# A change to a kernel

A Trainium2 kernel in raw Bass. Each change is traced through the code before it is run; then its result is given, and at the end why.

## The inputs

From the reference program:

~~~python
kernel_name = 'mk_macaron_d2_jaxref_r8_f25a0c'
~~~

The reference program's inputs, by name, type and shape:

~~~text
L0_attn_x: float32 [2, 1024, 128]
L0_attn_A_param: float32 [128]
L0_attn_B_vec: float32 [128]
L0_attn_C_vec: float32 [128]
L0_attn_D_vec: float32 [128]
L0_attn_W_proj: float32 [128, 128]
L0_attn_b_proj: float32 [128]
L0_attn_gamma: float32 [128]
L0_attn_beta: float32 [128]
L0_ffn_router_w: float32 [128, 16]
L0_ffn_router_b: float32 [16]
L0_ffn_gate_up_proj: float32 [16, 128, 256]
L0_ffn_gate_up_bias: float32 [16, 256]
L0_ffn_down_proj: float32 [16, 128, 128]
L0_ffn_down_bias: float32 [16, 128]
L1_attn_Wq: float32 [128, 128]
L1_attn_Wk: float32 [128, 128]
L1_attn_Wv: float32 [128, 128]
L1_attn_Wo: float32 [128, 128]
L1_attn_W_down_kv: float32 [128, 32]
L1_attn_W_up_k: float32 [32, 128]
L1_attn_W_up_v: float32 [32, 128]
L1_ffn_base_w: float32 [128, 128]
L1_ffn_base_b: float32 [128]
L1_ffn_gate_w: float32 [10, 128]
L1_ffn_lora_A: float32 [8, 16, 128]
L1_ffn_lora_B: float32 [8, 128, 16]
~~~

## The kernel

This version passes the check below. Parts that the changes do not touch are left out, as marked.

~~~python
import numpy as np
import concourse.bass as bass
from concourse import mybir
from contextlib import ExitStack
F32 = mybir.dt.float32
F32R = mybir.dt.float32r
ALU = mybir.AluOpType
ACT = mybir.ActivationFunctionType
AX = mybir.AxisListType
D = 128
NB, L = 2, 1024
T = NB * L
CH = 512
NC = T // CH
TPC = CH // 128
# ... lines 16 to 23 left out
H, HD = 16, 8
LAT = 32
G4, HG = 4, 4
KB = L // 128
QC = L // CH
SCALE = float(np.float32(1.0) / (np.sqrt(np.float32(D)) + np.float32(1e-8)))
CLAMP = 1.0e4
# ... lines 31 to 36 stand in the diff
UP_ON_ACT = (6, 24, 28, 38, 47, 59, 60, 70, 76, 86, 87, 92, 96, 104, 108)
BASE = {"in": (-14, -10, 2, 9), "ssm": (20, 34, 50, 66)}
# ... lines 39 to 60 left out
STAGES = {
# ... lines 62 to 69 left out
ONCE = {"ffn1a": {"first": 11, "second": 12}}
ORDERS = {
# ... lines 72 to 94 left out
def build(nc, io):
    ctx = ExitStack()
    with ctx:
        def sb(name, shape, dt=F32):
            return ctx.enter_context(nc.sbuf_tensor(name, shape, dt))
# ... lines 100 to 103 left out
        xn_parts = sb("xn_parts", [D, 2, T], F32R)
        xn_hi, xn_lo = xn_parts[:, 0, :], xn_parts[:, 1, :]
        ident = sb("ident", [128, 128])
        raw_w = sb("raw_w", [128, E0 * 3 * D])
# ... lines 108 to 151 left out
        glu = sb("glu", [128, 2, CH])
        up = sb("up", [128, 2, CH])
# ... lines 154 to 171 left out
        grow = sb("grow", [128, 2, L])
        k_decay = sb("k_decay", [128, 2, KB])
        fix = sb("fix", [128, 128])
        minus_one = sb("minus_one", [1, 128])
        half_one = sb("half_one", [1, 1])
        w0_parts = [w[:].rearrange("p e w d -> p (e w d)").rearrange("p (n i t) -> p n i t", n=3, i=2)
                    for w in (w0_hi, w0_lo)]
        q_stack = [w0_parts[g // 2][:, g % 2] for g in range(G4)]
        k_stack = [w0_parts[0][:, 2], sel0_all[:].rearrange("p e m -> p (e m)").rearrange("p (i t) -> p i t", i=2),
                   w0_parts[1][:, 2], score_all[:].rearrange("p (i t) -> p i t", i=2)]
# ... lines 182 to 194 stand in the diff
            at = CH * (c % QC)
            return score_all[:, at:at + CH], score_all[:, L + at:L + at + CH]
        gen_small = sb("gen_small", [128, 3])
# ... lines 198 to 204 stand in the diff
        flat = raw_w[:, E0 * 3 * D - NP * 2 * CH:]
        gen_s, gen_pt, gen_decays = flat[:, 0:L], flat[:, L:2 * L], flat[:, 2 * L:4 * L - 128]
# ... lines 207 to 213 stand in the diff
        T1, T2, LG, ST = (0, 1), 2, 5, 7
        Z, EW, OUT1 = 6, 3, 4
        G, U, S, O = 0, 1, (2, 3), 4
        SIDE_T1, SIDE_T2, SIDE = 5, 6, 7
        names = """x_loaded0 x_loaded1 x_loaded2 x_loaded3
# ... lines 219 to 228 left out
            z_ready z_copied ew_ready zs_ready zs_hi_ready zs_lo_ready out1_ready fin_ready out_copied
            cast_loaded prep_loaded stack0_loaded stack1_loaded stack2_loaded stack3_loaded
# ... lines 231 to 240 stand in the diff
        block = ctx.enter_context(nc.Block())
        def chunk(c):
            return slice(c * CH, (c + 1) * CH)
# ... lines 244 to 251 left out
        def side(engine, slot, chains, single={}):
# ... lines 253 to 260 left out
        def skewed(phase, engine, ops, once={}):
            stage, order, at = STAGES[phase], ORDERS[phase][engine], ONCE.get(phase, {})
            for step in range(NC + max(stage.values())):
                for name in once:
                    if at[name] == step:
                        once[name]()
                for name in order:
# ... lines 268 to 290 stand in the diff
        LATER = [(w_down[:], "w_down"), (w_up[:], "w_up"),
                 (grow[:], "grow"), (k_decay[:], "k_decay"), (fix[:], "fix")]
        @block.sync
        def _(sp):
            x_rows = io["x"].rearrange("(n p) d -> p n d", p=128)
            sp.dma_start(ident[:], io["ident"]).then_inc(s["ident_loaded"], 16)
# ... lines 297 to 301 left out
            for g in range(4):
                es = slice(per * g, per * (g + 1))
                sp.dma_start(raw[:, es, 0:2, :], io["gate_up"][:, es]).then_inc(s[f"w_loaded{g}"], 16)
                sp.dma_start(raw[:, es, 2, :], io["down"][:, es]).then_inc(s[f"w_loaded{g}"], 16)
            sp.dma_start(raw_s, io["squares"]).then_inc(s["squares_loaded"], 16)
            for dst, name in LATER:
                sp.dma_start(dst, io[name]).then_inc(s["prep_loaded"], 16)
            def stack(g, to, part, slots, at):
                rows = slice(H * HD // G4 * g, H * HD // G4 * (g + 1))
                for slot in slots:
# ... lines 312 to 335 stand in the diff
                sp.dma_start(out_rows[:, TPC * c:TPC * (c + 1), :], x_tok[:, TPC * c:TPC * (c + 1), :])\
                  .then_inc(s["out_stored"], 16)
            sp.wait_ge(s["out_stored"], 16 * NC)
        @block.gpsimd
        def _(pool):
# ... lines 341 to 368 left out
            def ssm_y_z(c):
                b = c % 2
                hi = L - 1 - c * CH % L
# ... lines 372 to 396 left out
            def split_squares(half):
                at = slice(4 * half, 4 * (half + 1))
# ... lines 399 to 401 left out
            def expert_lo(j):
# ... lines 403 to 405 left out
                pool.tensor_tensor(act_lo[:, j % NACT, :], act[:, j % NACT, :], act_hi[:, j % NACT, :].bitcast(F32),
                                   ALU.subtract).then_inc(s["lo_ready"], 1)
# ... lines 408 to 415 left out
            for slot in range(FIRST_SLOT, JOBS):
                side("pool", slot, chains, single)
# ... lines 418 to 427 stand in the diff
            for dst, name in SMALL:
                eng.dma_start(dst, io[name]).then_inc(s["small_loaded"], 16)
            def split_small():
# ... lines 431 to 434 left out
                eng.activation(db_hi[:], raw_db[:], ACT.Copy).then_inc(s["small_hi_ready"], 1)
# ... lines 436 to 523 left out
            def lora_hi(r, c):
# ... lines 525 to 528 left out
                eng.activation(act_hi[:, k % 2, :], act[:, k % 2, :], ACT.Copy).then_inc(s["zs_hi_ready"], 1)
            def keys_values(c):
                eng.wait_ge(s["kv_ready"], c + 1)
                if c >= 2:
                    eng.wait_ge(s["lat_ready"], c - 1)
                eng.activation(kv_f(c), bank[:, attn_banks(c)[1], :], ACT.Copy).then_inc(s["kv_copied"], 1)
# ... lines 535 to 541 stand in the diff
                eng.wait_ge(s["q_decayed"], 2 * c + 2)
                if c == 0:
                    eng.wait_ge(s["proj_ready"], NC)
                for i in range(2):
# ... lines 546 to 551 stand in the diff
                eng.activation(squares(c)[1], bank[:, attn_banks(c)[3], :], ACT.Square).then_inc(s["k_sq_ready"], 1)
            def key_hi(c):
                if c == 0:
                    eng.wait_ge(s["y_ready"], NC)
                for i in range(2):
                    eng.wait_ge(s["k_decayed"], 2 * c + i + 1)
# ... lines 558 to 564 stand in the diff
                keys_values(c)
                query_squares(c)
                query_hi(c)
            def attn_second(c):
                latents(c)
# ... lines 570 to 627 stand in the diff
                        eng.wait_ge(s["gen_neg"], n + 1)
                        eng.activation(gen_s, gen_s, ACT.Exp, bias=tops[:, b, 1:2],
                                       accum_out=tops[:, b, 2:3]).then_inc(s["gen_probs"], 1)
                        eng.wait_ge(s["gen_t"], n + 1)
                        eng.activation(gen_pt, bank[:, 2:4, :].rearrange("p a q -> p (a q)"), ACT.Copy)\
                           .then_inc(s["gen_tc"], 1)
# ... lines 634 to 663 left out
        def _(eng):
# ... lines 665 to 867 left out
            def query_decay(c):
                eng.wait_ge(s["q_ready"], c + 1)
                if c == 0:
                    eng.wait_ge(s["prep_loaded"], 16 * len(LATER))
                for i in range(2):
                    eng.scalar_tensor_tensor(out=q_f[:, i, :], in0=bank[:, attn_banks(c)[0], :], scalar=SCALE,
                                             in1=grow[:, 1 - i, place(c)], op0=ALU.mult, op1=ALU.mult)\
                        .then_inc(s["q_decayed"], 1)
            def query_lo(c):
                if c == 0:
                    eng.wait_ge(s["out1_ready"], NC)
                for i in range(2):
                    eng.wait_ge(s["q_hi_ready"], 2 * c + i + 1)
                    eng.tensor_tensor(q_lo[:, i, place(c)], q_f[:, i, :], q_hi[:, i, place(c)].bitcast(F32),
                                      ALU.subtract).then_inc(s["q_lo_ready"], 1)
            def key_decay(c):
                eng.wait_ge(s["k_sq_ready"], c + 1)
                for i in range(2):
                    eng.tensor_tensor(k_f[:, i, :], bank[:, attn_banks(c)[3], :], grow[:, i, place(c)], ALU.mult)\
                        .then_inc(s["k_decayed"], 1)
            def key_lo(c):
                eng.wait_ge(s["q_ready"], c + 1)
                for i in range(2):
                    eng.wait_ge(s["k_hi_ready"], 2 * c + i + 1)
                    eng.tensor_tensor(xn_parts[:, i, chunk(c)], k_f[:, i, :], k_hi[:, i, place(c)].bitcast(F32),
                                      ALU.subtract).then_inc(s["k_lo_ready"], 1)
            def maxima(c):
                b = c // QC
                eng.wait_ge(s["norms_ready"], c + 1)
                for i in range(2):
                    last = eng.reduce_max(head_max[:, b, i, c % QC:c % QC + 1], bank[:, attn_banks(c)[2 * i], :],
                                          axis=AX.X)
                last.then_inc(s["maxes_ready"], 1)
            def attn_first(c):
                query_decay(c)
                query_lo(c)
            def attn_second(c):
# ... lines 905 to 972 stand in the diff
                    with eng.Fori(0, KB) as qb:
                        eng.tensor_copy(gen_k, k_stack[g][:, 0, :].bitcast(F32))
# ... lines 975 to 981 stand in the diff
                            eng.wait_ge(s["gen_scored"], n + 1)
                            eng.scalar_tensor_tensor(out=gen_s, in0=bank[:, 0:2, :].rearrange("p a q -> p (a q)"),
                                                     scalar=gen_unscale, in1=grow[:, 1, :],
                                                     op0=ALU.mult, op1=ALU.mult).then_inc(s["gen_unscaled"], 1)
# ... lines 986 to 992 left out
                            eng.reduce_max(tops[:, b, 0:1], gen_s, axis=AX.X).then_inc(s["gen_max"], 1)
# ... lines 994 to 997 left out
                            eng.reciprocal(gen_recip, tops[:, b, 2:3]).then_inc(s["gen_recip"], 1)
                            eng.wait_ge(s["gen_recip"], n + 1)
                            eng.tensor_scalar(gen_heads[:, HD * j:HD * (j + 1)], bank[:, 4, 0:HD], gen_recip,
                                              None, ALU.mult).then_inc(s["gen_out"], 1)
                        eng.wait_ge(s["gen_out"], ((G4 * b + g) * KB + qb + 1) * HG)
# ... lines 1003 to 1008 stand in the diff
                    eng.tensor_tensor(xn_lo[:, chunk(c)], bank[:, heads_bank(c), :], xn_hi[:, chunk(c)].bitcast(F32),
                                      ALU.subtract).then_inc(s["ao_lo_ready"], 1)
            def attn_out(b):
                for c in range(QC * b, QC * (b + 1)):
                    eng.wait_ge(s["attn_out"], c + 1)
# ... lines 1014 to 1032 stand in the diff
            eng.memset(sel0_all[:].bitcast(F32), 0.0)
            eng.memset(score_all[:].bitcast(F32), 0.0).then_inc(s["pads_ready"], 1)
# ... lines 1035 to 1054 left out
        def _(pe):
# ... lines 1056 to 1176 left out
            def lora_front(r, c):
                k = (r - 2) * NC + c
                at = chunk(c)
# ... lines 1180 to 1188 left out
            def lora_back(r, c):
                k = (r - 2) * NC + c
                at = chunk(c)
# ... lines 1192 to 1204 left out
            def keys_values(c):
                at, out = chunk(c), bank[:, attn_banks(c)[1], :]
                pe.wait_ge(s["xn_ready"], nth_hi(LN_ATTN, c))
                if c == 0:
# ... lines 1209 to 1226 stand in the diff
                pe.wait_ge(s["lat_copied"], c + 1)
                pe.matmul(bank[:, attn_banks(c)[3], :], w_up[:, 0, :], lat_f(c), start=True, stop=True)\
                  .then_inc(s["k_ready"], 1)
            def values_in(c):
                for t in range(TPC):
                    last = pe.matmul(bank[:, attn_banks(c)[1], 128 * t:128 * (t + 1)],
                                     lat_f(c)[:, 128 * t:128 * (t + 1)], w_up[:, 1, :], start=True, stop=True)
                last.then_inc(s["v_ready"], 1)
# ... lines 1235 to 1240 stand in the diff
            def attn_first(c):
                keys_values(c)
                queries(c)
            def attn_second(c):
                latents(c)
# ... lines 1246 to 1281 stand in the diff
                                j = 2 * hp + a
                                rows = slice(32 * j, 32 * (j + 1))
                                last = pe.matmul(bank[:, 2 * (u % 3) + a, first:end],
# ... lines 1285 to 1325 stand in the diff
                    for j in range(HG):
                        n = (G4 * KB * b + block_of_queries) * HG + j
                        rows = slice(32 * j, 32 * (j + 1))
# ... lines 1329 to 1333 left out
                        for kb in range(KB):
                            last = pe.transpose(bank[:, 2 + kb // 4, 128 * (kb % 4):128 * (kb % 4 + 1)],
                                                gen_s[:, 128 * kb:128 * (kb + 1)], ident[:])
                        last.then_inc(s["gen_t"], 1)
                        pe.wait_ge(s["gen_tc"], n + 1)
                        for kb in range(KB):
# ... lines 1340 to 1350 stand in the diff
                                            ident[:])
                    last.then_inc(s["ao_t_ready"], 1)
            def attn_out(b):
                for c in range(QC * b, QC * (b + 1)):
                    pe.wait_ge(s["ao_lo_ready"], c + 1)
# ... lines 1356 to 1372 stand in the diff
                for b in range(NB):
                    attn_out(b)
# ... lines 1375 to 1395 left out
            def turn_back(c):
# ... lines 1397 to 1399 left out
                for t in range(TPC):
                    at = slice(c * CH + 128 * t, c * CH + 128 * (t + 1))
# ... lines 1402 to 1404 left out
def position_tables():
    t = np.arange(L, dtype=np.float64)
    side = np.array([-1.0, 1.0])
    grow = np.exp(-DECAY * side[:, None] * (t - L // 2))
# ... lines 1409 to 1451 left out
    arrays, io = {}, {}
# ... lines 1453 to 1455 left out
        io[name] = nc.dram_tensor(f"in_{name}", v.shape, mybir.dt.from_np(v.dtype), kind="ExternalInput").ap()
# ... lines 1457 to 1460 left out
~~~

## The check

Each version is built for the chip and then run in the instruction-level simulator with its race detector on. The run must end, and the outputs must be finite and agree with the reference within bounds. A version can fail by a data race, a semaphore race, a deadlock, NaN or inf, wrong values, a read of memory that it has not written, or a refusal by the build. The simulator fills memory that was never written with NaN and refuses most reads of bytes that still belong to an earlier tile.

## Change 1, to the kernel above

~~~diff
--- before.py
+++ after.py
@@ -31,6 +31,7 @@
 DECAY = 0.01 * 0.01
 VW = HD + 1
 NP = 4
+LATE_FIRST, LATE_STEP = 33, 8
 SAFE_BOUND = 40.0
 WQ, WK, WV, WO = 4, 5, 6, 7
 JOBS = 2 * NC * E0
@@ -182,13 +183,20 @@
         q_hi = gelu_parts[:].rearrange("p (i c) t -> p i (c t)", i=2)
         q_lo = act_parts[:, 0:4, :].rearrange("p (i c) t -> p i (c t)", i=2)
         k_hi = early[:].bitcast(F32R)
-        values = raw_w[:, 0:KB * H * VW].rearrange("p (k h v) -> p k h v", k=KB, h=H)
+        values = [v.rearrange("p (k h v) -> p k h v", k=KB, h=H)
+                  for v in (raw_w[:, 0:KB * H * VW], act[:].rearrange("p n t -> p (n t)")[:, 0:KB * H * VW])]
         probs = raw_w[:, E0 * 3 * D - NP * 2 * CH:].rearrange("p (n t) -> p n t", n=NP)
         q_f, k_f = glu_s, up
         def kv_f(c):
             return glu[:, c % 2, :]
         def lat_f(c):
             return tmp[0:LAT, c % 2, :]
+        def raw_of(parts, c):
+            return parts[:, c - QC, :]
+        def late_f(i):
+            return glu[:, i % 2, :]
+        def late(i):
+            return i % 2, QC + i // 2 % QC
         def place(c):
             return slice(c % QC * CH, (c % QC + 1) * CH)
         def squares(c):
@@ -198,7 +206,9 @@
         head_max = sb("head_max", [128, NB, 2, QC])
         tops = sb("tops", [128, NB, 3])
         bound = sb("bound", [1, NB, 2])
-        small_scores = sb("small_scores", [1, NB], mybir.dt.int32)
+        top_bound = sb("top_bound", [1, 1])
+        small_scores = sb("small_scores", [1, 1], mybir.dt.int32)
+        spare1 = sb("spare1", [1, 1])
         minus_c = sb("minus_c", [128, NB])
         out_t = resid
         out_recip = sb("out_recip", [128, TPC, HG])
@@ -207,7 +217,7 @@
         gen_k = act_hi[:, 0:2, :].rearrange("p a t -> p (a t)")
         gen_q = act_hi[:, 2, 0:128]
         gen_v = tmp[:].rearrange("p a t -> p (a t)")[:, 0:KB * HG * VW].rearrange("p (k h v) -> p k h v", k=KB, h=HG)
-        gen_decay = up[:].rearrange("p a t -> p (a t)")
+        gen_decay = glu[:].rearrange("p a t -> p (a t)")
         gen_heads = tmp[:, 1, CH - HG * HD:]
         gen_unscale, gen_recip, gen_spare = gen_small[:, 0:1], gen_small[:, 1:2], gen_small[:, 2:3]
         bank = ctx.enter_context(nc.psum_tensor("bank", [128, 8, CH], F32))
@@ -231,10 +241,8 @@
             kv_ready q_ready q_sq_ready q_decayed k_decayed kv_copied lat_ready lat_copied k_ready v_ready k_sq_ready
             k_hi_ready k_lo_ready v_copied q_hi_ready q_lo_ready norms_ready maxes_ready tops_ready
             tops_row bound_step bound_ready sqrt_ready minus_c_ready flag_ready neg_ready
-            ao_ready ao_t_ready ao_hi_ready ao_lo_ready attn_out""".split()
-        names += [f"{n}{b}" for b in range(NB) for n in
-                  ("scored", "fixed", "exped", "pv_done", "ot_copied", "ot_ready",
-                   "recip_ready", "normed")]
+            q_raw k_raw group_done max_ready ao_ready ao_t_ready ao_hi_ready ao_lo_ready attn_out""".split()
+        names += "scored fixed exped pv_done ot_copied ot_ready recip_ready normed".split()
         names += """gen_staged gen_scored gen_unscaled gen_clipped gen_decayed gen_max gen_neg gen_probs
             gen_t gen_tc gen_pv gen_recip gen_out gen_table""".split()
         s = {n: sem(n) for n in names}
@@ -268,23 +276,22 @@
                     if 0 <= step - stage[name] < NC:
                         ops[name](step - stage[name])
         def attn_banks(c):
-            return ((4, 5, 6, 7), (0, 1, 2, 3), (4, 5, 2, 3), (0, 1, 6, 7))[c]
+            return ((4, 5, 6, 7), (0, 1, 2, 3))[c % QC]
         def heads_bank(c):
             return c
         def out_bank(c):
             return 4 + c
-        def bound_bank(b):
-            return attn_banks(QC * b)[3]
+        BOUND = attn_banks(QC)[3]
         UNITS = G4 * QC * KB * 2
         def unit(u):
             i = u // 2 % KB
-            return u // (4 * KB), u // (2 * KB) % QC, i // 2 + i % 2 * (KB // 2), u % 2
+            return u // (4 * KB) % G4, u // (2 * KB) % QC, i // 2 + i % 2 * (KB // 2), u % 2
         def fixes(u):
             g, qc, kb, hp = unit(u)
             return 2 * (CH // 128) * (u // (2 * KB)) + 2 * (kb % (CH // 128)) + hp + 1
         SLOTS = 4
         def stacks_in(g, b):
-            return 16 * 2 * SLOTS * (QC if g == 0 else 1) * (b + 1)
+            return 16 * 2 * SLOTS * (b + (QC if g == 0 else 1))
         SMALL = [(raw_r[:, 0:E0], "router_w"), (raw_r[:, E0:E0 + E1], "gate_w"),
                  (router_b[:], "router_b"), (raw_db[0:E0, :], "down_bias"), (raw_db[E0:2 * E0, :], "down_bias"),
                  (b_gate[:], "b_gate"), (b_up[:], "b_up"), (vecs[:], "vecs")]
@@ -312,24 +319,29 @@
                     sp.dma_start(to[slot:128:SLOTS, :, at].bitcast(F32), part[rows].bitcast(F32))\
                       .then_inc(s[f"stack{g}_loaded"], 16)
             sp.wait_ge(s["down_done"], JOBS)
-            for b in range(NB):
-                if b >= 1:
-                    sp.wait_ge(s["ao_ready"], b)
-                for c in range(QC * b, QC * (b + 1)):
-                    sp.wait_ge(s["q_hi_ready"], 2 * c + 2)
-                    stack(0, q_stack[0], q_hi[:, :, place(c)], (0, 1), place(c))
-                    sp.wait_ge(s["q_lo_ready"], 2 * c + 2)
-                    stack(0, q_stack[0], q_lo[:, :, place(c)], (2, 3), place(c))
-                    sp.wait_ge(s["k_hi_ready"], 2 * c + 2)
-                    stack(0, k_stack[0], k_hi[:, :, place(c)], (0, 2), place(c))
-                    sp.wait_ge(s["k_lo_ready"], 2 * c + 2)
-                    stack(0, k_stack[0], xn_parts[:, :, chunk(c)], (1, 3), place(c))
-                sp.wait_ge(s["norms_ready"], QC * (b + 1))
-                for g in range(1, G4):
-                    stack(g, q_stack[g], q_hi, (0, 1), slice(0, L))
-                    stack(g, q_stack[g], q_lo, (2, 3), slice(0, L))
-                    stack(g, k_stack[g], k_hi, (0, 2), slice(0, L))
-                    stack(g, k_stack[g], xn_parts[:, :, L * b:L * (b + 1)], (1, 3), slice(0, L))
+            for c in range(QC):
+                sp.wait_ge(s["q_hi_ready"], 2 * c + 2)
+                stack(0, q_stack[0], q_hi[:, :, place(c)], (0, 1), place(c))
+                sp.wait_ge(s["q_lo_ready"], 2 * c + 2)
+                stack(0, q_stack[0], q_lo[:, :, place(c)], (2, 3), place(c))
+                sp.wait_ge(s["k_hi_ready"], 2 * c + 2)
+                stack(0, k_stack[0], k_hi[:, :, place(c)], (0, 2), place(c))
+                sp.wait_ge(s["k_lo_ready"], 2 * c + 2)
+                stack(0, k_stack[0], xn_parts[:, :, chunk(c)], (1, 3), place(c))
+            def whole_stack(g, b):
+                stack(g, q_stack[g], q_hi, (0, 1), slice(0, L))
+                stack(g, q_stack[g], q_lo, (2, 3), slice(0, L))
+                stack(g, k_stack[g], k_hi, (0, 2), slice(0, L))
+                stack(g, k_stack[g], xn_parts[:, :, L * b:L * (b + 1)], (1, 3), slice(0, L))
+            for g in range(1, G4):
+                if g == G4 - 1:
+                    sp.wait_ge(s["norms_ready"], NC)
+                whole_stack(g, 0)
+            for name in ("q_hi_ready", "q_lo_ready", "k_hi_ready", "k_lo_ready"):
+                sp.wait_ge(s[name], 2 * NC)
+            for g in range(G4):
+                sp.wait_ge(s["group_done"], g + 1)
+                whole_stack(g, 1)
             out_rows = io["out"].rearrange("(n p) d -> p n d", p=128)
             for c in range(NC):
                 sp.wait_ge(s["out_copied"], c + 1)
@@ -418,10 +430,19 @@
                 if slot >= 0:
                     expert_lo(slot)
             skewed("ffn1a", "pool", {"norm": lambda c: norm(LN_FFN1A, c), "b_norm": lambda c: norm(LN_ATTN, c)})
-            for b in range(NB):
-                pool.wait_ge(s["bound_ready"], b + 1)
-                pool.tensor_tensor(bound[:, b, 1:2], bound[:, b, 0:1], half_one[:], ALU.pow)\
-                    .then_inc(s["sqrt_ready"], 1)
+            pool.wait_ge(s["bound_ready"], 1)
+            pool.tensor_tensor(bound[:, :, 1], bound[:, :, 0], half_one[:, :].to_broadcast([1, NB]), ALU.pow)\
+                .then_inc(s["sqrt_ready"], 1)
+            def late_hi(i):
+                side, c = late(i)
+                part, whole, done = ((q_hi, "q_decayed", "q_hi_ready") if i < 2 * QC else
+                                     (k_hi, "k_decayed", "k_hi_ready"))
+                pool.wait_ge(s[whole], 2 * c + side + 1)
+                pool.tensor_scalar(part[:, side, place(c)], late_f(i), 1.0, None, ALU.mult).then_inc(s[done], 1)
+            for g in range(G4):
+                pool.wait_ge(s[f"stack{g}_loaded"], stacks_in(g, 0))
+            for i in range(4 * QC):
+                late_hi(i)
             skewed("ffn1b", "pool", {"norm": lambda c: norm(LN_FFN1B, c)})
         @block.scalar
         def _(eng):
@@ -535,7 +556,9 @@
             def query_squares(c):
                 if c >= 2:
                     eng.wait_ge(s["norms_ready"], c - 1)
-                eng.wait_ge(s["q_decayed"], 2 * c + 2)
+                    eng.wait_ge(s["q_ready"], c + 1)
+                else:
+                    eng.wait_ge(s["q_decayed"], 2 * c + 2)
                 eng.activation(squares(c)[0], bank[:, attn_banks(c)[0], :], ACT.Square, scale=SCALE)\
                    .then_inc(s["q_sq_ready"], 1)
             def query_hi(c):
@@ -546,6 +569,8 @@
                     eng.activation(q_hi[:, i, place(c)], q_f[:, i, :], ACT.Copy).then_inc(s["q_hi_ready"], 1)
             def latents(c):
                 eng.wait_ge(s["lat_ready"], c + 1)
+                if c >= 2:
+                    eng.wait_ge(s["v_ready"], c - 1)
                 eng.activation(lat_f(c), bank[0:LAT, attn_banks(c)[2], :], ACT.Copy).then_inc(s["lat_copied"], 1)
             def key_squares(c):
                 eng.wait_ge(s["k_ready"], c + 1)
@@ -558,7 +583,7 @@
                     eng.activation(k_hi[:, i, place(c)], k_f[:, i, :], ACT.Copy).then_inc(s["k_hi_ready"], 1)
             def values_out(c):
                 eng.wait_ge(s["v_ready"], c + 1)
-                eng.activation(values[:, TPC * (c % QC):TPC * (c % QC + 1), :, 0:HD],
+                eng.activation(values[c // QC][:, TPC * (c % QC):TPC * (c % QC + 1), :, 0:HD],
                                bank[:, attn_banks(c)[1], :].rearrange("p (t h d) -> p t h d", t=TPC, h=H), ACT.Copy)\
                    .then_inc(s["v_copied"], 1)
             def attn_first(c):
@@ -570,58 +595,56 @@
                 key_squares(c)
                 key_hi(c)
                 values_out(c)
-            def attn_pair(c, d):
-                keys_values(c)
-                query_squares(c)
-                latents(c)
-                query_hi(c)
-                keys_values(d)
-                key_squares(c)
-                key_hi(c)
-                query_squares(d)
-                latents(d)
-                query_hi(d)
-                values_out(c)
-                key_squares(d)
-                key_hi(d)
-                values_out(d)
-            def attn_fast(b):
-                for u in range(UNITS):
+            def attn_rest():
+                attn_first(1)
+                latents(1)
+                keys_values(2)
+                key_squares(1)
+                key_hi(1)
+                values_out(1)
+                query_squares(2)
+                latents(2)
+                keys_values(3)
+                key_squares(2)
+                values_out(2)
+                query_squares(3)
+                latents(3)
+                key_squares(3)
+                values_out(3)
+            def attn_fast():
+                for u in range(NB * UNITS):
                     g, qc, kb, hp = unit(u)
+                    b = u // UNITS
                     if kb // (CH // 128) == qc:
-                        eng.wait_ge(s[f"fixed{b}"], fixes(u))
+                        eng.wait_ge(s["fixed"], fixes(u))
                     else:
-                        eng.wait_ge(s[f"scored{b}"], u + 1)
+                        eng.wait_ge(s["scored"], u + 1)
                     if u >= NP:
-                        eng.wait_ge(s[f"pv_done{b}"], (u - NP) // 2 + 1)
+                        eng.wait_ge(s["pv_done"], (u - NP) // 2 + 1)
                     pair = bank[:, 2 * (u % 3):2 * (u % 3) + 2, :].rearrange("p a q -> p (a q)")
                     eng.activation(probs[:, u % NP, :], pair, ACT.Exp, bias=minus_c[:, b:b + 1])\
-                       .then_inc(s[f"exped{b}"], 1)
+                       .then_inc(s["exped"], 1)
             def attn_heads(b):
                 for c in range(QC * b, QC * (b + 1)):
                     eng.wait_ge(s["ao_t_ready"], c + 1)
                     eng.activation(xn_hi[:, chunk(c)], bank[:, heads_bank(c), :], ACT.Copy)\
                        .then_inc(s["ao_hi_ready"], 1)
             def attention():
-                attn_first(1)
-                attn_second(1)
-                for b in range(NB):
-                    if b >= 1:
-                        attn_pair(QC * b, QC * b + 1)
-                    eng.wait_ge(s["neg_ready"], b + 1)
-                    eng.activation(minus_c[:, b:b + 1], bank[:, bound_bank(b), 0:1], ACT.Copy)\
-                       .then_inc(s["minus_c_ready"], 1)
-                    eng.wait_ge(s["minus_c_ready"], b + 1)
-                    eng.wait_ge(s["flag_ready"], b + 1)
-                    fast = eng.value_load(small_scores[0:1, b:b + 1], min_val=0, max_val=1)
-                    with eng.If(fast):
-                        attn_fast(b)
-                    with eng.Else():
+                attn_rest()
+                eng.wait_ge(s["neg_ready"], 1)
+                eng.activation(minus_c[:], bank[:, BOUND, 0:NB], ACT.Copy).then_inc(s["minus_c_ready"], 1)
+                eng.wait_ge(s["minus_c_ready"], 1)
+                eng.wait_ge(s["flag_ready"], 1)
+                fast = eng.value_load(small_scores[0:1, 0:1], min_val=0, max_val=1)
+                with eng.If(fast):
+                    attn_fast()
+                with eng.Else():
+                    eng.dma_start(gen_decays, io["decay"]).then_inc(s["gen_table"], 16)
+                    for b in range(NB):
                         attn_general(b)
                 for b in range(NB):
                     attn_heads(b)
             def attn_general(b):
-                eng.dma_start(gen_decays, io["decay"]).then_inc(s["gen_table"], 16)
                 with eng.Fori(0, G4 * KB) as block_of_queries:
                     for j in range(HG):
                         n = (G4 * KB * b + block_of_queries) * HG + j
@@ -905,68 +928,104 @@
                 key_decay(c)
                 key_lo(c)
                 maxima(c)
-            def attn_pair(c, d):
-                query_decay(c)
-                query_lo(c)
-                key_decay(c)
-                key_lo(c)
-                query_decay(d)
-                query_lo(d)
-                maxima(c)
-                key_decay(d)
-                key_lo(d)
-                maxima(d)
-            def attn_bound(b):
-                eng.wait_ge(s["maxes_ready"], QC * (b + 1))
-                eng.tensor_reduce(tops[:, b, 0:2], head_max[:, b], axis=AX.X, op=ALU.max)\
-                    .then_inc(s["bound_step"], 1)
-                eng.wait_ge(s["bound_step"], b + 1)
-                eng.tensor_tensor(tops[:, b, 2:3], tops[:, b, 0:1], tops[:, b, 1:2], ALU.mult)\
+            def query_raw(c):
+                eng.wait_ge(s["q_ready"], c + 1)
+                eng.tensor_copy(raw_of(q_f, c), bank[:, attn_banks(c)[0], :]).then_inc(s["q_raw"], 1)
+            def key_raw(c):
+                eng.wait_ge(s["k_ready"], c + 1)
+                eng.tensor_copy(raw_of(k_f, c), bank[:, attn_banks(c)[3], :]).then_inc(s["k_raw"], 1)
+            def attn_rest():
+                query_decay(1)
+                query_lo(1)
+                key_decay(1)
+                key_lo(1)
+                query_raw(2)
+                maxima(1)
+                key_raw(2)
+                query_raw(3)
+                maxima(2)
+                key_raw(3)
+                maxima(3)
+            def late_decay(i):
+                side, c = late(i)
+                if i == 0:
+                    eng.wait_ge(s["lat_ready"], NC)
+                if i < 2 * QC:
+                    eng.scalar_tensor_tensor(out=late_f(i), in0=raw_of(q_f, c), scalar=SCALE,
+                                             in1=grow[:, 1 - side, place(c)], op0=ALU.mult, op1=ALU.mult)\
+                        .then_inc(s["q_decayed"], 1)
+                else:
+                    eng.tensor_tensor(late_f(i), raw_of(k_f, c), grow[:, side, place(c)], ALU.mult)\
+                        .then_inc(s["k_decayed"], 1)
+            def late_lo(i):
+                side, c = late(i)
+                if i == 0:
+                    for g in range(G4):
+                        eng.wait_ge(s[f"stack{g}_loaded"], stacks_in(g, 0))
+                if i < 2 * QC:
+                    hi, lo, ready, done = q_hi, q_lo[:, side, place(c)], "q_hi_ready", "q_lo_ready"
+                else:
+                    hi, lo, ready, done = k_hi, xn_parts[:, side, chunk(c)], "k_hi_ready", "k_lo_ready"
+                eng.wait_ge(s[ready], 2 * c + side + 1)
+                eng.tensor_tensor(lo, late_f(i), hi[:, side, place(c)].bitcast(F32), ALU.subtract)\
+                    .then_inc(s[done], 1)
+            def attn_bound():
+                eng.wait_ge(s["maxes_ready"], NC)
+                eng.tensor_reduce(tops[:, :, 0:2], head_max[:], axis=AX.X, op=ALU.max).then_inc(s["bound_step"], 1)
+                eng.wait_ge(s["bound_step"], 1)
+                eng.tensor_tensor(tops[:, :, 2:3], tops[:, :, 0:1], tops[:, :, 1:2], ALU.mult)\
                     .then_inc(s["tops_ready"], 1)
-                eng.wait_ge(s["tops_row"], b + 1)
-                eng.reduce_max(bound[:, b, 0:1], bank[0:1, bound_bank(b), 0:128], axis=AX.X)\
-                    .then_inc(s["bound_ready"], 1)
-                eng.wait_ge(s["bound_ready"], b + 1)
-                eng.tensor_scalar(small_scores[:, b:b + 1], bound[:, b, 0:1], SAFE_BOUND ** 2, None, ALU.is_le)\
+                eng.wait_ge(s["tops_row"], 1)
+                eng.reduce_max(bound[:, :, 0], bank[0:1, BOUND, 0:NB * 128].rearrange("p (b t) -> p b t", b=NB),
+                               axis=AX.X).then_inc(s["bound_ready"], 1)
+                eng.reduce_max(top_bound[:], bank[0:1, BOUND, 0:NB * 128], axis=AX.X).then_inc(s["max_ready"], 1)
+                eng.wait_ge(s["max_ready"], 1)
+                eng.tensor_scalar(small_scores[:], top_bound[:], SAFE_BOUND ** 2, None, ALU.is_le)\
                     .then_inc(s["flag_ready"], 1)
-                eng.wait_ge(s["flag_ready"], b + 1)
-            def attn_fast(b):
+                eng.wait_ge(s["flag_ready"], 1)
+            def attn_fast():
                 def take_out(n):
-                    g, qc = n // QC, n % QC
                     o = 6 + n % 2
-                    eng.wait_ge(s[f"pv_done{b}"], KB * (n + 1))
+                    eng.wait_ge(s["pv_done"], KB * (n + 1))
                     if n >= 2:
-                        eng.wait_ge(s[f"ot_ready{b}"], n - 1)
-                    eng.tensor_copy(out_t[:, n % 2, :], bank[:, o, :]).then_inc(s[f"ot_copied{b}"], 1)
+                        eng.wait_ge(s["ot_ready"], n - 1)
+                    eng.tensor_copy(out_t[:, n % 2, :], bank[:, o, :]).then_inc(s["ot_copied"], 1)
                 def normalize(n):
-                    g, qc = n // QC, n % QC
+                    b, g, qc = n // (QC * G4), n // QC % G4, n % QC
                     rows = bank[:, 6 + n % 2, :].rearrange("p (t j m) -> p t j m", t=TPC, j=HG)
-                    eng.wait_ge(s[f"ot_ready{b}"], n + 1)
-                    eng.reciprocal(out_recip[:], rows[:, :, :, HD]).then_inc(s[f"recip_ready{b}"], 1)
-                    eng.wait_ge(s[f"recip_ready{b}"], n + 1)
+                    eng.wait_ge(s["ot_ready"], n + 1)
+                    eng.reciprocal(out_recip[:], rows[:, :, :, HD]).then_inc(s["recip_ready"], 1)
+                    eng.wait_ge(s["recip_ready"], n + 1)
                     at = KB * b + TPC * qc
                     place = x_tok[:, at:at + TPC, HG * HD * g:HG * HD * (g + 1)]
                     ins = eng.tensor_tensor(place.rearrange("p t (j d) -> p t j d", j=HG), rows[:, :, :, 0:HD],
                                             out_recip[:, :, :, None].to_broadcast([128, TPC, HG, HD]), ALU.mult)
-                    ins.then_inc(s[f"normed{b}"], 1)
-                for u in range(UNITS):
+                    ins.then_inc(s["normed"], 1)
+                for u in range(NB * UNITS):
                     g, qc, kb, hp = unit(u)
                     if kb // (CH // 128) == qc:
                         i = kb % (CH // 128)
                         turned = fix[:, None, :].to_broadcast([128, 2, 128])
                         pair = bank[:, 2 * (u % 3):2 * (u % 3) + 2, 128 * i:128 * (i + 1)]
-                        eng.wait_ge(s[f"scored{b}"], u + 1)
+                        eng.wait_ge(s["scored"], u + 1)
                         eng.tensor_tensor(pair, pair, turned, ALU.mult)\
-                            .then_inc(s[f"fixed{b}"], 1)
+                            .then_inc(s["fixed"], 1)
+                    if 0 < u <= UNITS and u % (UNITS // G4) == 0:
+                        eng.memset(spare1[:], 0.0).then_inc(s["group_done"], 1)
+                    i, at = (u - LATE_FIRST) // LATE_STEP, (u - LATE_FIRST) % LATE_STEP
+                    if at == 0 and 1 <= i <= 4 * QC:
+                        late_lo(i - 1)
+                    if at == 0 and 0 <= i < 4 * QC:
+                        late_decay(i)
                     n = u // (2 * KB)
                     if u % (2 * KB) == 5 and n > 0:
                         take_out(n - 1)
                     if u % (2 * KB) == 13 and n > 0:
                         normalize(n - 1)
-                take_out(G4 * QC - 1)
-                normalize(G4 * QC - 1)
+                take_out(NB * G4 * QC - 1)
+                normalize(NB * G4 * QC - 1)
             def attn_general(b):
-                eng.wait_ge(s["gen_table"], 16 * (b + 1))
+                eng.wait_ge(s["gen_table"], 16)
                 for g in range(G4):
                     eng.wait_ge(s[f"stack{g}_loaded"], stacks_in(g, b))
                 for g in range(G4):
@@ -975,7 +1034,7 @@
                         eng.tensor_copy(gen_q, q_stack[g][:, 0, bass.ds(128 * qb, 128)].bitcast(F32))
                         eng.tensor_copy(gen_unscale, k_decay[:, 0, bass.ds(qb, 1)])
                         eng.tensor_copy(gen_decay, gen_decays[:, bass.ds(L - 128 - 128 * qb, L)])
-                        eng.tensor_copy(gen_v, values[:, :, HG * g:HG * (g + 1), :])\
+                        eng.tensor_copy(gen_v, values[b][:, :, HG * g:HG * (g + 1), :])\
                             .then_inc(s["gen_staged"], 1)
                         for j in range(HG):
                             n = ((G4 * b + g) * KB + qb) * HG + j
@@ -1003,6 +1062,8 @@
                         eng.tensor_copy(gen_spare, gen_recip)
                         eng.tensor_copy(x_tok[:, bass.ds(KB * b + qb, 1), HG * HD * g:HG * HD * (g + 1)]
                                         .rearrange("p a d -> p (a d)"), gen_heads)
+                    if b == 0:
+                        eng.memset(spare1[:], 0.0).then_inc(s["group_done"], 1)
             def attn_heads(b):
                 for c in range(QC * b, QC * (b + 1)):
                     eng.wait_ge(s["ao_hi_ready"], c + 1)
@@ -1014,19 +1075,20 @@
                     eng.tensor_tensor(x[:, chunk(c)], bank[:, out_bank(c), :], x[:, chunk(c)], ALU.add)\
                         .then_inc(s["x_ready"], 1)
             def attention():
-                eng.memset(values[:, :, :, HD:VW], 1.0)
-                attn_first(1)
-                attn_second(1)
                 for b in range(NB):
-                    if b >= 1:
-                        attn_pair(QC * b, QC * b + 1)
-                    attn_bound(b)
-                    fast = eng.value_load(small_scores[0:1, b:b + 1], min_val=0, max_val=1)
-                    with eng.If(fast):
-                        attn_fast(b)
-                    with eng.Else():
-                        attn_general(b)
-                    eng.memset(tops[:, b, 0:1], 0.0).then_inc(s["ao_ready"], 1)
+                    eng.memset(values[b][:, :, :, HD:VW], 1.0)
+                attn_rest()
+                attn_bound()
+                fast = eng.value_load(small_scores[0:1, 0:1], min_val=0, max_val=1)
+                with eng.If(fast):
+                    attn_fast()
+                with eng.Else():
+                    attn_general(0)
+                    for i in range(4 * QC):
+                        late_decay(i)
+                        late_lo(i)
+                    attn_general(1)
+                eng.memset(tops[:, 0, 0:1], 0.0).then_inc(s["ao_ready"], 1)
                 for b in range(NB):
                     attn_heads(b)
                     attn_out(b)
@@ -1209,18 +1271,20 @@
                     pe.wait_ge(s["x_ready"], nth(X_FFN1A, NC - 1))
                 elif c == 1:
                     pe.wait_ge(s["xn_ready"], nth_hi(LN_ATTN, NC - 1))
+                else:
+                    pe.wait_ge(s["v_copied"], c - 1)
                 split_matmul(out, sq_hi[:, WK, :], sq_lo[:, WK, :], xn_hi[:, at], xn_lo[:, at], True, False)
                 split_matmul(out, sq_hi[:, WV, :], sq_lo[:, WV, :], xn_hi[:, at], xn_lo[:, at], False, True)\
                     .then_inc(s["kv_ready"], 1)
             def queries(c):
                 at = chunk(c)
+                if c >= 2:
+                    pe.wait_ge(s["maxes_ready"], c - 1)
                 split_matmul(bank[:, attn_banks(c)[0], :], sq_hi[:, WQ, :], sq_lo[:, WQ, :], xn_hi[:, at], xn_lo[:, at],
                              True, True).then_inc(s["q_ready"], 1)
             def latents(c):
                 pe.wait_ge(s["prep_loaded"], 16 * len(LATER))
                 pe.wait_ge(s["kv_copied"], c + 1)
-                if c == QC + 1:
-                    pe.wait_ge(s["ao_ready"], 1)
                 pe.matmul(bank[0:LAT, attn_banks(c)[2], :], w_down[:], kv_f(c), start=True, stop=True)\
                   .then_inc(s["lat_ready"], 1)
             def keys(c):
@@ -1235,6 +1299,10 @@
             def norms(c):
                 pe.wait_ge(s["q_sq_ready"], c + 1)
                 pe.wait_ge(s["k_sq_ready"], c + 1)
+                if c >= 2:
+                    pe.wait_ge(s["q_raw"], c - 1)
+                else:
+                    pe.wait_ge(s["q_decayed"], 2 * c + 2)
                 pe.matmul(bank[:, attn_banks(c)[0], :], same_head[:], squares(c)[0], start=True, stop=True)
                 pe.matmul(bank[:, attn_banks(c)[2], :], same_head[:], squares(c)[1], start=True, stop=True)\
                   .then_inc(s["norms_ready"], 1)
@@ -1246,36 +1314,46 @@
                 keys(c)
                 values_in(c)
                 norms(c)
-            def attn_pair(c, d):
-                latents(c)
-                keys_values(d)
-                keys(c)
-                values_in(c)
-                queries(d)
-                latents(d)
-                norms(c)
-                keys(d)
-                values_in(d)
-                norms(d)
-            def attn_bound(b):
-                pe.wait_ge(s["tops_ready"], b + 1)
-                pe.wait_ge(s["k_decayed"], 2 * QC * (b + 1))
-                pe.transpose(bank[0:1, bound_bank(b), 0:128], tops[:, b, 2:3], ident[:]).then_inc(s["tops_row"], 1)
-            def attn_spread(b):
-                pe.wait_ge(s["sqrt_ready"], b + 1)
-                pe.wait_ge(s["flag_ready"], b + 1)
-                pe.matmul(bank[:, bound_bank(b), 0:1], minus_one[:], bound[:, b, 1:2], start=True, stop=True)\
+            def attn_rest():
+                attn_first(1)
+                latents(1)
+                keys_values(2)
+                keys(1)
+                values_in(1)
+                queries(2)
+                latents(2)
+                norms(1)
+                keys_values(3)
+                keys(2)
+                values_in(2)
+                queries(3)
+                latents(3)
+                norms(2)
+                keys(3)
+                values_in(3)
+                norms(3)
+            def attn_bound():
+                pe.wait_ge(s["tops_ready"], 1)
+                pe.wait_ge(s["k_raw"], NC - QC)
+                for b in range(NB):
+                    last = pe.transpose(bank[0:1, BOUND, 128 * b:128 * (b + 1)], tops[:, b, 2:3], ident[:])
+                last.then_inc(s["tops_row"], 1)
+            def attn_spread():
+                pe.wait_ge(s["sqrt_ready"], 1)
+                pe.wait_ge(s["flag_ready"], 1)
+                pe.matmul(bank[:, BOUND, 0:NB], minus_one[:], bound[:, :, 1], start=True, stop=True)\
                   .then_inc(s["neg_ready"], 1)
-                pe.wait_ge(s["v_copied"], QC * (b + 1))
-                pe.wait_ge(s["minus_c_ready"], b + 1)
-            def attn_fast(b):
+                pe.wait_ge(s["v_copied"], NC)
+                pe.wait_ge(s["minus_c_ready"], 1)
+            def attn_fast():
                 def scores(u):
                     g, qc, kb, hp = unit(u)
+                    b = u // UNITS
                     if u % (UNITS // G4) == 0:
                         pe.wait_ge(s[f"stack{g}_loaded"], stacks_in(g, b))
                     before = min(max(128 * kb - CH * qc, 0), CH)
                     if u >= 3:
-                        pe.wait_ge(s[f"exped{b}"], u - 2)
+                        pe.wait_ge(s["exped"], u - 2)
                     for side, first, end in ((1, 0, before), (0, before, CH)):
                         for a in range(2):
                             if first < end:
@@ -1285,41 +1363,37 @@
                                                  k_stack[g][rows, side, 128 * kb:128 * (kb + 1)],
                                                  q_stack[g][rows, side, CH * qc + first:CH * qc + end],
                                                  start=True, stop=True, tile_position=(32 * j, 0))
-                    last.then_inc(s[f"scored{b}"], 1)
+                    last.then_inc(s["scored"], 1)
                 def weigh(t):
                     n, i = t // KB, t % KB
                     g, _, kb, _ = unit(2 * t)
+                    b = 2 * t // UNITS
                     if i == 0 and n >= 2:
-                        pe.wait_ge(s[f"normed{b}"], n - 1)
+                        pe.wait_ge(s["normed"], n - 1)
                     for j in range(HG):
                         u = 2 * t + j // 2
-                        pe.wait_ge(s[f"exped{b}"], u + 1)
-                        last = pe.matmul(bank[32 * j:32 * j + VW, 6 + n % 2, :], values[:, kb, HG * g + j, :],
+                        pe.wait_ge(s["exped"], u + 1)
+                        last = pe.matmul(bank[32 * j:32 * j + VW, 6 + n % 2, :], values[b][:, kb, HG * g + j, :],
                                          probs[:, u % NP, CH * (j % 2):CH * (j % 2 + 1)],
                                          start=i == 0, stop=i == KB - 1, tile_position=(0, 32 * j))
-                    last.then_inc(s[f"pv_done{b}"], 1)
+                    last.then_inc(s["pv_done"], 1)
                 def turn(n):
-                    pe.wait_ge(s[f"ot_copied{b}"], n + 1)
+                    pe.wait_ge(s["ot_copied"], n + 1)
                     for t in range(TPC):
                         last = pe.transpose(bank[:, 6 + n % 2, 128 * t:128 * (t + 1)],
                                             out_t[:, n % 2, 128 * t:128 * (t + 1)], ident[:])
-                    last.then_inc(s[f"ot_ready{b}"], 1)
-                steps = UNITS // 2
+                    last.then_inc(s["ot_ready"], 1)
+                steps = NB * UNITS // 2
                 for t in range(steps + 2):
                     if t < steps:
                         scores(2 * t)
-                    if t == steps and b + 1 < NB:
-                        pe.wait_ge(s[f"exped{b}"], UNITS - 2)
-                        keys_values(QC * (b + 1))
                     if t >= 2:
                         weigh(t - 2)
                     if t < steps:
                         scores(2 * t + 1)
                     if t % KB == 5 and t >= KB:
                         turn(t // KB - 1)
-                if b + 1 < NB:
-                    queries(QC * (b + 1))
-                turn(G4 * QC - 1)
+                turn(NB * G4 * QC - 1)
             def attn_general(b):
                 with pe.Fori(0, G4 * KB) as block_of_queries:
                     pe.wait_ge(s["gen_staged"], G4 * KB * b + block_of_queries + 1)
@@ -1340,11 +1414,8 @@
                             last = pe.matmul(bank[:, 4, 0:HD], gen_pt[:, 128 * kb:128 * (kb + 1)],
                                              gen_v[:, kb, j, 0:HD], start=kb == 0, stop=kb == KB - 1)
                         last.then_inc(s["gen_pv"], 1)
-                if b + 1 < NB:
-                    pe.wait_ge(s["ao_ready"], b + 1)
-                    attn_first(QC * (b + 1))
             def attn_heads(b):
-                pe.wait_ge(s["ao_ready"], b + 1)
+                pe.wait_ge(s["ao_ready"], 1)
                 for c in range(QC * b, QC * (b + 1)):
                     for t in range(TPC):
                         last = pe.transpose(bank[:, heads_bank(c), 128 * t:128 * (t + 1)], x_tok[:, TPC * c + t, :],
@@ -1356,17 +1427,14 @@
                     split_matmul(bank[:, out_bank(c), :], sq_hi[:, WO, :], sq_lo[:, WO, :], xn_hi[:, chunk(c)],
                                  xn_lo[:, chunk(c)], True, True).then_inc(s["attn_out"], 1)
             def attention():
-                attn_first(1)
-                attn_second(1)
-                for b in range(NB):
-                    if b >= 1:
-                        attn_pair(QC * b, QC * b + 1)
-                    attn_bound(b)
-                    attn_spread(b)
-                    fast = pe.value_load(small_scores[0:1, b:b + 1], min_val=0, max_val=1)
-                    with pe.If(fast):
-                        attn_fast(b)
-                    with pe.Else():
+                attn_rest()
+                attn_bound()
+                attn_spread()
+                fast = pe.value_load(small_scores[0:1, 0:1], min_val=0, max_val=1)
+                with pe.If(fast):
+                    attn_fast()
+                with pe.Else():
+                    for b in range(NB):
                         attn_general(b)
                 for b in range(NB):
                     attn_heads(b)
~~~

### Trace

1. Hunks in order.
- Constants: `LATE_FIRST, LATE_STEP = 33, 8`.
- `values` becomes two views, raw_w and act. `raw_of`, `late_f` (glu) and `late` are new.
- `top_bound` and `spare1` are new, `small_scores` shrinks, and `gen_decay` moves from up to glu.
- Semaphores: per-batch names merge; q_raw, k_raw, group_done and max_ready are added.
- `attn_banks` repeats with c % QC, `BOUND` is bank 7, `unit` takes g modulo 4, and `stacks_in` changes.
- SP: stacks for batch 0, then batch 1 behind group_done.
- Pool: one sqrt for both batches, then `late_hi`.
- ACT: `query_squares` and `latents` waits, `attn_rest`, one `attn_fast` of 256 units.
- DVE: `query_raw`, `key_raw`, `late_decay`, `late_lo`, one bound, group_done.
- PE: new waits in `keys_values`, `queries` and `norms`; `attn_rest`, a joint bound, 256 units.

2. Stack counts. `stack` issues two DMAs, and four calls make 8 × 16 = 128. Group 0 in batch 0 gets two chunks, 256; `stacks_in(0, 0)` = 16·2·4·2 = 256 and `stacks_in(0, 1)` = 384. For g ≥ 1 the values are 128 and 256. These agree.

3. Can a batch 1 stack overwrite one still being read? UNITS = 128, so group_done rises at u = 32, 64, 96, 128. At u = 32 the unit is g=1, qc=0, kb=0, so the DVE has just passed `eng.wait_ge(s["scored"], u + 1)` = 33. Matmuls complete in program order, so units 0 to 31 have finished with stack 0. At u = 128 the same wait is 129, covering stack 3.

4. Does this cycle? PE `scores(128)` needs stack 0 at 384, hence group_done ≥ 1 and the four late counts at 8. `late_decay(i)` runs at u = 33, 41, ..., 89 and `late_lo` at 41, ..., 97, all before u = 128. The first `late_lo` waits for all batch 0 stacks; group 3 of those needs norms_ready 4, reached before the fast path. SP waits for group_done 4 last, and PE needs that stack only at unit 224. No cycle.

5. Late counts. i=0 is side 0, c=2: pool waits q_decayed 5, DVE waits q_hi_ready 5. i=3 is side 1, c=3: 8. i=4 starts k at 5. ACT raises q_hi_ready 1 to 4 and pool 5 to 8. Pool first waits for the stacks, whose DMAs follow q_hi_ready ≥ 4, so the increments of the two engines are ordered. `late_f` uses glu[i % 2]; `late_lo(i-1)` precedes `late_decay(i)` and waits for pool's read. The kv contents of glu are covered by lat_ready ≥ 4.

6. Raw buffers. `query_raw(2)` writes glu_s[0] after `query_lo(1)`, which waited for q_hi_ready 4, so ACT's reads are over. `key_raw(2)` writes up[0] after `key_lo(1)`, with k_hi_ready 4, so ACT's reads are over there too.

7. values[1] covers 8·16·9 = 1152 elements of act per partition. The ones are written by the DVE after `query_lo(0)` waited out1_ready ≥ NC. The lines showing which reads of act that covers are partly left out. V columns come from `values_out(2)` and (3); PE waits v_copied 4 and, through flag_ready, the memset.

8. PE writes in `attn_rest`.
- `keys_values(2)`, bank 5: v_copied ≥ 1 frees it.
- `queries(2)`, bank 4: maxes_ready ≥ 1, after the DVE's reads of banks 4 and 6 and its earlier `key_decay(0)` of bank 7.
- `keys(3)`, bank 3: follows maxes_ready 2.
- `norms(2)`, banks 4 and 6: waits q_sq_ready 3, k_sq_ready 3, q_raw 1.
- Bound transposes into bank 7: k_raw ≥ 2 and tops_ready.
- Fast scores, banks 0 to 5: flag_ready and v_copied 4 cover the reads.
PE against readers is ordered.

9. Wait order among the engines for c = 2, 3. ACT `query_squares(2)` needs norms_ready 1 and q_ready 3; `keys_values(3)` needs kv_ready 4, which needs v_copied 2 and norms(1), both earlier on ACT. `latents(3)` needs v_ready 2. The DVE's `maxima(1)` supplies maxes_ready 2 for `queries(3)`. It runs to the end.

10. What about the two readers of one bank? For c ≥ 2 ACT now does `eng.wait_ge(s["q_ready"], c + 1)` and then Square on `attn_banks(c)[0]`. The DVE does `eng.wait_ge(s["q_ready"], c + 1)` and then `tensor_copy` from the same bank, all 128 partitions. For c = 2 that is bank 4, for c = 3 bank 0. The removed line `eng.wait_ge(s["q_decayed"], 2 * c + 2)` put ACT after the DVE; it now holds only for c < 2. Does any other wait order them? ACT does not wait on q_raw; the DVE does not wait on q_sq_ready before `query_raw`. The only q_raw wait is PE's, downstream of both. They are unordered.

11. The same for k. `key_decay` waits k_sq_ready, so DVE follows ACT. `key_raw` waits only `k_ready`, as does `key_squares`; bank 7 at c = 2 and bank 3 at c = 3. Nothing orders these either. The Trainium skill's PSUM page says a ScalarE read and a VectorE read of one bank × quadrant at once raise PSUM_COLLISION, reads against reads included, and colliding readers mostly get wrong data. Both engines may be released by one increment. For q at c = 2, ACT still has `values_out(1)` before it and the DVE has `key_lo(1)`; nothing there forces the spans apart.

12. Remaining places. Pool's pow has operands [1, 2] in SBUF, legal for GpSimd. `bound[:, :, 1]` is written by pool before sqrt_ready, which PE awaits. The two `reduce_max` reads of bank 7 both precede flag_ready, and PE's matmul into it waits flag_ready. In the Else path `gen_decay` on glu is used before `late_decay`, on the DVE, and raw k in up survives. No build rule is met.

13. Weighing. Counts and the wait graph hold. Steps 10 and 11 stay open: same-bank ACT and DVE reads in batch 1 that lost the ordering batch 0 keeps. No written value is disturbed, so only a detector of PSUM bank conflicts would object; whether it counts two reads is the remaining doubt. The forecast is a PSUM bank conflict, first at bank 4 between `query_raw(2)` and `query_squares(2)` or at bank 7 in the k pair.

Verdict before the run: it fails with a data race (chance of passing: 42 in 100).

### Result

The version failed with a data race.

~~~text
PsumBankConflict: PSUM bank conflict (core 0): DVE READ(bank) and the earlier Activation READ(bank) both use PSUM bank 4, partitions 0-31, and nothing orders them: the earlier instruction is Activation instruction #476 and engine DVE is only synchronized with Activation instructions through #474.
Prior Instruction I-2075 : ACT Activation wait:S[q_ready]>=3 out=[dt.float32r@score_t_set:[[2048, 128], [1, 512]]] in=[dt.float32@bank_set+2048:[[4096, 128], [1, 512]], 0, 0.0883883461356163, 0] func=ActivationFunctionType.Square  update:S[q_sq_ready]++1
Current Instruction I-4954 : DVE TensorCopy wait:S[q_ready]>=3 out=[dt.float32@glu_s_set:[[1024, 128], [1, 512]]] in=[dt.float32@bank_set+2048:[[4096, 128], [1, 512]]]  update:S[q_raw]++1
~~~

## Trying a fix

Step 10 found it: Activation #476, `query_squares(2)`, and `query_raw(2)` both wait only q_ready 3 on bank 4; DVE is synchronized through #474. ACT must await q_raw, restoring batch 0's order. Step 11's k pair has the same slip; `key_raw` must await k_sq_ready, as `key_decay` does.

~~~diff
--- before.py
+++ after.py
@@ -557,5 +557,5 @@
                 if c >= 2:
                     eng.wait_ge(s["norms_ready"], c - 1)
-                    eng.wait_ge(s["q_ready"], c + 1)
+                    eng.wait_ge(s["q_raw"], c - 1)
                 else:
                     eng.wait_ge(s["q_decayed"], 2 * c + 2)
@@ -933,5 +933,5 @@
                 eng.tensor_copy(raw_of(q_f, c), bank[:, attn_banks(c)[0], :]).then_inc(s["q_raw"], 1)
             def key_raw(c):
-                eng.wait_ge(s["k_ready"], c + 1)
+                eng.wait_ge(s["k_sq_ready"], c + 1)
                 eng.tensor_copy(raw_of(k_f, c), bank[:, attn_banks(c)[3], :]).then_inc(s["k_raw"], 1)
             def attn_rest():
~~~

Counts q_raw 1 and 2 put `query_squares(2)` and (3) after the DVE copies; k_sq_ready 3 and 4 put the `key_raw` copies after ACT. Each completion implies q_ready or k_ready. No cycle appears: `query_raw(2)` needs only `key_hi(1)`, earlier on ACT, and `key_squares(2)` needs `maxima(1)` through `queries(2)` at most for chunk 0's count, and `norms(1)` through kv_ready 4. Left-out uses of act and the late path remain the main risk. Chance of passing: 77 in 100.

The patched version passed the check.

The run confirms that the two waits together pass the check; the patched version was not run on a chip. They cure by real order and give up the overlap of ACT's and DVE's reads. The k hunk was not tested alone.

"both wait only q_ready 3" is false: ACT also waits norms_ready 1. "needs only `key_hi(1)`" omits q_ready 3. For "needs `maxima(1)` through `queries(2)`", maxes_ready 1 comes from `maxima(0)`.

## Why change 1 failed

The deciding rule comes from the Trainium skill's PSUM page: different engines may not touch one bank and quadrant at once, reads included. The message reports a breach of it. Before the change, `eng.wait_ge(s["q_decayed"], 2 * c + 2)` put ACT's Square after DVE's reads, and `key_decay`'s wait for k_sq_ready put DVE after ACT. By that page overlapping reads on a chip mostly return wrong data, so harm is possible there.

The trace in hindsight. The forecast was right, and step 10 decided it.

Step 9 is false in "both earlier on ACT": `values_out(1)`, which raises v_copied to 2, is ACT's, but norms(1) is a PE instruction; ACT supplies only the squares it waits for.

Step 13 is false in "only a detector of PSUM bank conflicts would object": colliding readers mostly get wrong data, as step 11 itself says, so the copy of q or its square could be wrong on a chip.

The result settles step 13's doubt: two reads count. The k pair of step 11 is also unordered in the code, and the patched version orders it, though no run reported it. Step 7 rested partly on left-out lines for the earlier reads of act.

To carry over. When a change replaces a wait on one reader's result by a wait on the producer, or adds a reader, check whether another engine can access the same PSUM bank and 32-partition quadrant at the same time; reads by two engines need an order too.
